# A change to a kernel

A Trainium2 kernel in raw Bass. Each change is traced through the code before it is run; then its result is given, and at the end why.

## The inputs

From the reference program:

~~~python
kernel_name = 'mk_gnn_preln_d4_gnn_r8_5c6352'
~~~

The reference program's inputs, by name, type and shape:

~~~text
x: float32 [3750, 256]
src: int32 [63750]
dst: int32 [63750]
edge_attr_64: float32 [63750, 64]
edge_type_8: int32 [63750]
L0_gnn_conv_weights: float32 [8, 4, 256, 64]
L0_gnn_attn_l: float32 [8, 4, 64]
L0_gnn_attn_r: float32 [8, 4, 64]
L0_gnn_h_bias: float32 [256]
L1_gnn_W: float32 [256, 10]
L1_gnn_bias: float32 [10]
L1_gnn_cluster_emb: float32 [10, 256]
L2_gnn_eps: float32 []
L2_gnn_ee_w1: float32 [64, 256]
L2_gnn_ee_b1: float32 [256]
L2_gnn_ee_w2: float32 [256, 256]
L2_gnn_ee_b2: float32 [256]
L2_gnn_w1: float32 [256, 1024]
L2_gnn_b1: float32 [1024]
L2_gnn_g1: float32 [1024]
L2_gnn_be1: float32 [1024]
L2_gnn_w2: float32 [1024, 1024]
L2_gnn_b2: float32 [1024]
L2_gnn_g2: float32 [1024]
L2_gnn_be2: float32 [1024]
L2_gnn_w3: float32 [1024, 256]
L2_gnn_b3: float32 [256]
L2_gnn_bn_g: float32 [256]
L2_gnn_bn_b: float32 [256]
L3_gnn_gamma: float32 [256]
L3_gnn_beta: float32 [256]
L3_gnn_W_l: float32 [256, 256]
L3_gnn_b_l: float32 [256]
L3_gnn_W_r: float32 [256, 256]
~~~

## The kernel

This version passes the check below. Parts that the changes do not touch are left out, as marked.

~~~python
from contextlib import ExitStack
import concourse.bass as bass
from concourse import mybir
P = 128
F32 = mybir.dt.float32
BF16 = mybir.dt.bfloat16
I32 = mybir.dt.int32
ALU = mybir.AluOpType
ACT = mybir.ActivationFunctionType
AX = mybir.AxisListType.X
DVE = mybir.EngineType.DVE
PE = mybir.EngineType.PE
BIG = 1e30
LN_EPS = 1e-5
class Steps:
    def __init__(self, eng, sem):
        self.eng, self.sem, self.n, self.u, self.per = eng, sem, 0, None, 0
    def __call__(self, ins):
        self.n += 1
        ins.then_inc(self.sem, 1)
        self.eng.wait_ge(self.sem, self.n if self.u is None else self.u * self.per + self.n)
    def enter(self, u, per):
        self.u, self.per, self.first = u, per, self.n
    def leave(self, trips):
        assert self.n - self.first == self.per, (self.n - self.first, self.per)
        self.n, self.u = self.first + trips * self.per, None
def gnn(nc, x, src, dst, edge_attr, edge_type, conv_w, attn_l, attn_r, h_bias, gcn_w, gcn_b, cluster,
        eps, ee_w1, ee_b1, ee_w2, ee_b2, w1, b1, g1, be1, w2, b2, g2, be2, w3, b3, bn_g, bn_b,
        gamma, beta, w_l, b_l, w_r, out):
    N, D = x.shape
    E = src.shape[0]
    R, H, _, DH = conv_w.shape
    RH = R * H
    K = gcn_w.shape[1]
    HID = w1.shape[1]
    ED = edge_attr.shape[1]
    KH = HID // P
    NT = -(-N // P)
    NJ = NT // 2
    NTAIL = N - (NT - 1) * P
    NPAD = NT * P
    LB, LT = 4, 125
    T = LB * LT
    IT = T // 10
    IL = IT // 2
    EFULL = E // P
    ETAIL = E - EFULL * P
    AW = NPAD + 40
    assert D == 2 * P and R * D == 2048 and NT % 2 == 0 and AW >= N + P and T * P >= E and EFULL == T - 2
    PAD_DST = 8000.0
    feat_d = nc.dram_tensor("feat_d", (NPAD, R * D), F32).ap()
    el_d = nc.dram_tensor("el_d", (NPAD, RH), F32).ap()
    y_d = nc.dram_tensor("y_d", (NPAD, K), F32).ap()
    h2_d = nc.dram_tensor("h2_d", (NPAD, D), F32).ap()
    h3_d = nc.dram_tensor("h3_d", (NPAD, D), F32).ap()
    rel_d = nc.dram_tensor("rel_d", (T * P,), BF16).ap()
    with ExitStack() as ctx:
        def sb(name, shape, dt=F32):
            return ctx.enter_context(nc.sbuf_tensor(name, shape, dt))
        def sem(name):
            return ctx.enter_context(nc.semaphore(name))
        PS = ctx.enter_context(nc.psum_tensor("PS", [P, 8, 512], F32))
        X = sb("X", [P, NT, D])
        ACC = sb("ACC", [P, 3, AW])
        HS = sb("HS", [P, 2, AW])
        SL = sb("SL", [P, 10, D])
        OHB = sb("OHB", [P, 1280])
        AL = sb("AL", [P, 2048])
        BG = sb("BG", [P, 15872])
        DREL = sb("DREL", [P, T + 5])
        IDXST = sb("IDXST", [P, T], I32)
        IDXS = sb("IDXS", [P, T], I32)
        BASE = sb("BASE", [1, T], I32)
        IX = sb("IX", [P, 2, 10], I32)
        IDENT = sb("IDENT", [P, P])
        IOTA = sb("IOTA", [P, P])
        IOTP = sb("IOTP", [P, 2])
        EPSC = sb("EPSC", [P, 1])
        W1A = sb("W1A", [ED + 1, D])
        EW2 = sb("EW2", [P, 2, D])
        GW = sb("GW", [P, 2, K])
        CE = sb("CE", [K, D])
        CW = sb("CW", [P, K])
        GB = sb("GB", [P, K])
        STAT = sb("STAT", [P, 2, 12])
        XST = sb("XST", [P, NT, 6])
        MV = sb("MV", [P, NT, 2])
        RS = sb("RS", [P, NT])
        NB = sb("NB", [P, NT])
        DG = sb("DG", [P, NT])
        COL = sb("COL", [P, 16])
        COL8 = sb("COL8", [P, 4, KH])
        SM = sb("SM", [P, 2, 8])
        YM = sb("YM", [P, 2, 8])
        REP = sb("REP", [LT, 2, LB, H])
        QEC = sb("QEC", [LT, 2, LB, H])
        QC = sb("QC", [LT, 4, LB])
        QI = sb("QI", [LT, 2, LB], I32)
        ALS = sb("ALS", [P, 2, 20])
        ONES = sb("ONES", [P, P])
        B2C, B1C, CSUM, CB2, SC2 = COL[:, 0:2], COL[:, 2:4], COL[:, 4:6], COL[:, 6:8], COL[:, 8:9]
        ACF = ACC[:, :, :].rearrange("p a n -> p (a n)")
        HSF = HS[:, :, :].rearrange("p a n -> p (a n)")
        SLF = SL[:, :, :].rearrange("p a n -> p (a n)")
        WALL = ACF[:, 0:4096].rearrange("p (c n) -> p c n", c=2)
        STAGE = ACF[:, 4096:8192].rearrange("p (i n) -> p i n", i=2)
        ATT = STAGE
        MF, MB, MFN, MBN = (ACF[0:LT, 8192 + 512 * i:8704 + 512 * i] for i in range(4))
        TF, STF = (ACF[0:LT, 10240 + 512 * i:10752 + 512 * i] for i in range(2))
        RELQ = ACF[0:LT, 11264:11520].bitcast(BF16)
        DI, SI, TI = (SLF[0:LT, 512 * i:512 * i + 512].bitcast(I32) for i in range(3))
        DF, SF = (SLF[0:LT, 1536 + 512 * i:2048 + 512 * i] for i in range(2))
        RELF = SLF[0:LT, 0:512]
        TM = HSF[:, 0:T * R].rearrange("p (t r) -> p t r", r=R)
        OHT = HSF[:, 4000:5280].bitcast(BF16).rearrange("p (h q e) -> p h q e", h=2, q=2)
        ELS = HSF[:, 6560:6560 + NT * RH].rearrange("p (t r) -> p t r", r=RH)
        EF, EB, EX = (HSF[0:LT, 2048 * i:2048 * i + 2048].rearrange("p (h n) -> p h n", h=H) for i in range(3))
        HT = BG[:, 0:2 * NPAD].rearrange("p (c n) -> p c n", c=2)
        SA = BG[:, 2 * NPAD:15872]
        ELA = SA[:, 0:T * H]
        FS, BS = (SA[0:LT, 5120 * i:5120 * i + 2048].rearrange("p (h n) -> p h n", h=H) for i in range(2))
        RB = SA[:, 6144:6784].bitcast(BF16).rearrange("p (h e) -> p h e", h=2)
        QR = SA[0:1, 6784:6784 + T].bitcast(I32)
        TMP = OHB[:, 0:10 * RH].rearrange("p (h n) -> p h n", h=2)
        ER = SA[:, 2048:2048 + NT * RH]
        ERB = ACF[:, 0:(NT + 1) * 3 * RH // 2].bitcast(BF16)
        AW_ = SA[:, 3072:3200].rearrange("p (c n) -> p c n", c=2)
        QE = QEC[:, :, :, :]
        ROWS = [HT[0:H, 0, 512 * i:512 * i + T + 1] for i in range(7)] + \
               [HT[0:H, 1, 512 * i:512 * i + T + 1] for i in range(7)]
        CF, CBK = ROWS[11:13]
        AR = OHB[:, 0:768].rearrange("p (i n) -> p i n", i=2)
        HR = OHB[:, 768:1280].rearrange("p (i n) -> p i n", i=2)
        HTR = BG[:, 15360:15872].rearrange("p (i c n) -> p i c n", i=2, c=2)
        HB = AL[:, 0:D]
        CSR = AL[:, D:2 * D].rearrange("p (c n) -> p c n", c=2)
        OH = OHB[:, :].rearrange("p (k n) -> p k n", k=10)
        EA = AL[:, 0:320].rearrange("p (k n) -> p k n", k=5)
        EAT = AL[0:ED + 1, 320:960].rearrange("p (k n) -> p k n", k=5)
        Y = AL[:, 960:960 + NT * K].rearrange("p (t k) -> p t k", k=K)
        HM = [BG[:, 15104:15616], AL[:, 1260:1772], BG[:, 15616:15872]]
        Z = AL[:, 1260:1260 + NT * K].rearrange("p (t k) -> p t k", k=K)
        ZM = AL[:, 1560:1560 + NT]
        SR = AL[:, 1590:1610].rearrange("p (i k) -> p i k", i=2)
        STR = AL[0:K, 1610:1866].rearrange("p (i n) -> p i n", i=2)
        W1S = BG[:, 0:2048].rearrange("p (c n) -> p c n", c=2)
        W2S = BG[:, 2048:10240].rearrange("p (c n) -> p c n", c=KH)
        W3S = BG[:, 10240:12288].rearrange("p (c n) -> p c n", c=KH)
        BR = [BG[:, 13312:14336], BG[:, 12288:13312]]
        SLOTS = [SL, BG[:, 10240:12800].rearrange("p (k n) -> p k n", k=10)]
        ELSL = SLF[:, 0:20 * H].rearrange("p (b k h) -> p b k h", b=2, k=10)
        B3R, GNR, BNR = (BG[:, 14336 + D * i:14336 + D * (i + 1)] for i in range(3))
        ZR = AL[:, :].rearrange("p (i n) -> p i n", i=2)
        H1T = SLF[:, 0:2048].rearrange("p (i c n) -> p i c n", i=2, c=KH)
        HIN = OHB[:, 0:512].rearrange("p (i c n) -> p i c n", i=2, c=2)
        H2R = OHB[:, 512:1024].rearrange("p (i n) -> p i n", i=2)
        WRAW = HSF[:, 0:1024].rearrange("p (w o n) -> p w o n", w=2, o=2)
        WLR = HSF[:, 1024:2048].rearrange("p (w c n) -> p w c n", w=2, c=2)
        HALL = BG[:, 0:NT * D].rearrange("p (t n) -> p t n", n=D)
        HR3 = AL[:, 0:2 * D].rearrange("p (i n) -> p i n", i=2)
        GMR, BTR, BLR = (HSF[:, 2048 + D * i:2048 + D * (i + 1)] for i in range(3))
        S = {}
        def s(name):
            if name not in S:
                S[name] = sem(name)
            return S[name]
        EDGE_ORDER = [[("sum", 0)], [("sum", 1), ("hidden", 0)], [("sum", 2)], [("sum", 3), ("hidden", 1)], [],
                      [("sum", 4), ("hidden", 2)], [("turn", 0)], [], [], []]
        gath = [sem(f"gathered{k}") for k in range(4)]
        def gathered(eng, g, w, b, h):
            eng.wait_ge(gath[2 * b + h], 5 * 16 * (IL * g + w + 1))
        def oh_count(g, u, h):
            return (2 * IT + 1) * (g - 1) + 2 * u + h + 1
        def mine(eng, ins, name, value):
            ins.then_inc(s(name), 1)
            eng.wait_ge(s(name), value)
        def pairs(eng, step=None, per=0):
            assert NJ % 3 == 0
            first = step.n if step else 0
            with eng.Fori(0, NJ // 3) as w:
                for b in range(3):
                    if step:
                        step.enter(3 * w + b, per)
                    yield 3 * w + b
                    if step:
                        assert step.n - first == per
                        step.n = first
            if step:
                step.n, step.u = first + NJ * per, None
        def rows_out(k, n):
            return 16 * (NJ * k + n + 1)
        def bc(ap, shape):
            return ap.broadcast_to(shape)
        def rows(d, t):
            return d[bass.ds(t * P, P), :]
        block = ctx.enter_context(nc.Block())
        @block.sync
        def _(sp):
            def load(dst_ap, src_ap, name):
                sp.dma_start(dst_ap, src_ap).then_inc(s(name), 16)
            def row(ap, n):
                return ap.partition_broadcast(n)
# ... lines 203 to 255 left out
            def edge_rows(par, u, last):
                sp.wait_ge(s("ea_used"), IT * par + u + 1)
                load(EA[:, 0:4, :], ea_even[:, bass.ds(5 * u, 4), par, :], "ea_in")
                if not last:
                    load(EA[:, 4:5, :], ea_even[:, bass.ds(5 * u + 4, 1), par, :], "ea_in")
                elif par == 0:
                    load(EA[0:ETAIL, 4, :], edge_attr[EFULL * P:E, :], "ea_in")
                else:
                    load(EA[:, 4, :], ea_even[:, 5 * u + 3, par, :], "ea_in")
            sp.wait_ge(s("f0_done"), NT + 2)
            with sp.Fori(0, IT - 1) as u:
                edge_rows(0, u, False)
            edge_rows(0, IT - 1, True)
            for j in pairs(sp):
                for i in range(2):
                    sp.wait_ge(s("n2_hr"), 2 * j + i + 1)
                    load(rows(h2_d, 2 * j + i), HR[:, i, :], f"rows_out{i}")
            with sp.Fori(0, IT - 1) as u:
                edge_rows(1, u, False)
            edge_rows(1, IT - 1, True)
# ... lines 276 to 282 left out
            for i in range(2):
                sp.wait_ge(s(f"m_y{i}"), NJ)
            for w, a in ((0, w_l), (1, w_r)):
                load(WRAW[:, w, :, :], a.rearrange("(o p) n -> p o n", p=P), "l3_in")
# ... lines 287 to 298 left out
            sp.wait_ge(s("o_ready"), NT)
            load(out[(NT - 1) * P:N, :], HR[0:NTAIL, 1, :], "rows_out1")
            for i in range(2):
                sp.wait_ge(s(f"rows_out{i}"), rows_out(2, NJ))
            sp.wait_ge(s("el_out"), 16)
            sp.wait_ge(s("y_out"), 16)
        @block.gpsimd
        def _(pool):
# ... lines 307 to 310 left out
            pool.iota(IOTA[:, :], pattern=[[1, P]], base=0, channel_multiplier=0,
                      allow_small_or_imprecise_dtypes=True).then_inc(s("const_ready"), 1)
            pool.iota(IOTP[:, :], pattern=[[P, 2]], base=0, channel_multiplier=1,
                      allow_small_or_imprecise_dtypes=True).then_inc(s("const_ready"), 1)
            def gather(g, table, width, idx):
                with pool.Fori(0, IL) as w:
                    step.enter(w, 2)
                    for b in range(2):
                        u = 2 * w + b
                        if g == 0:
                            pool.wait_ge(s("el_slots"), u + 1)
                        else:
                            pool.wait_ge(s("agg_ps"), T * (g - 1) + 10 * u + 10)
                        step(pool.tensor_copy(IX[:, b, :], idx[:, bass.ds(10 * u, 10)]))
                        pool.nop(nofuse=True)
                        for k in range(10):
                            pool.indirect_dma_start(
                                ELSL[:, b, k, :] if g == 0 else SLOTS[b][:, k, 0:width], None, table,
                                bass.IndirectOffsetOnAxis(ap=IX[:, b, k:k + 1], axis=0),
                            ).then_inc(gath[2 * b + k // 5], 16)
                    step.leave(IL)
            pool.wait_ge(s("idx_ready"), 2)
            pool.wait_ge(s("el_out"), 16)
            gather(0, el_d.rearrange("n (r h) -> (n r) h", r=R), H, IDXST)
            pool.wait_ge(s("el_slots"), IT + 2)
            pool.wait_ge(s("e_all"), 1)
            pool.memset(ACF[:, 0:8192], 0.0).then_inc(s("acc_zero"), 1)
            for i in range(2):
                pool.wait_ge(s(f"rows_out{i}"), rows_out(0, NJ))
            gather(1, feat_d.rearrange("n (r d) -> (n r) d", r=R), D, IDXST)
            pool.wait_ge(s("y_out"), 16)
            gather(2, y_d, K, IDXS)
            for i in range(2):
                pool.wait_ge(s(f"rows_out{i}"), rows_out(1, NJ))
            gather(3, h2_d, D, IDXS)
            for i in range(2):
                pool.wait_ge(s(f"m_y{i}"), NJ)
                pool.wait_ge(s(f"m_hin{i}"), NJ)
            pool.memset(ACC[:, 0:2, :], 0.0).then_inc(s("acc_zero"), 1)
            pool.wait_ge(s("h3_out"), 16 * (NT // 5))
            gather(4, h3_d, D, IDXS)
        @block.scalar
        def _(act):
            step = Steps(act, s("act_steps"))
            def rstd(l):
                act.wait_ge(s("norm_stats"), l + 1)
                act.activation(RS[:, :], MV[:, :, 1], ACT.Sqrt, bias=EPSC[:, 0:1]).then_inc(s("norm_sqrt"), 1)
                act.wait_ge(s("norm_scale"), l + 1)
            def norm_rows(l, used):
                rstd(l)
                for j in pairs(act):
                    for i in range(2):
                        t = 2 * j + i
                        for name, k, c in used:
                            act.wait_ge(s(name.format(i=i)), k(j, t))
                        act.activation(HR[:, i, :], X[:, bass.ds(t, 1), :], ACT.Relu, scale=RS[:, bass.ds(t, 1)],
                                       bias=NB[:, bass.ds(t, 1)]).then_inc(s(f"n{l}_hr"), 1)
            def norm_ring(l):
                rstd(l)
                for t in range(NT):
                    if t >= 10:
                        act.wait_ge(s(("n0_tp", "n1_used")[l]), t - 9)
                    act.activation(SL[:, t % 10, :], X[:, t, :], ACT.Relu, scale=RS[:, t:t + 1],
                                   bias=NB[:, t:t + 1]).then_inc(s(f"n{l}_hr"), 1)
            norm_ring(0)
            act.wait_ge(s("small_in"), 16 * 15)
            act.activation(B1C, B1C, ACT.Relu).then_inc(s("b1_relu"), 1)
            act.sem_inc(s("el_slots"), 2)
            with act.Fori(0, IL) as w:
                for b in range(2):
                    for h in range(2):
                        gathered(act, 0, w, b, h)
                    act.activation(ELA[:, bass.ds(10 * (2 * w + b) * H, 10 * H)].rearrange("p (k h) -> p k h", h=H),
                                   ELSL[:, b, :, :], ACT.Copy).then_inc(s("el_slots"), 1)
            act.wait_ge(s("e_ps"), 1)
            step(act.activation(EF, PS[0:LT, 0:H, 0:LB * P], ACT.Copy))
            act.activation(EB, PS[0:LT, 0:H, 0:LB * P], ACT.Copy).then_inc(s("e_sb"), 1)
            act.wait_ge(s("e_shift"), 1)
            act.activation(EX, EX, ACT.Exp).then_inc(s("e_exp"), 1)
            act.wait_ge(s("e_exp"), 1)
            act.activation(EF, EX, ACT.Copy).then_inc(s("x_sb"), 1)
            act.activation(EB, EX, ACT.Copy).then_inc(s("x_sb"), 1)
            act.wait_ge(s("alpha_ps"), 1)
            step(act.activation(AL[:, 0:T * H].rearrange("p (b t h) -> p b h t", b=LB, h=H),
                                PS[:, 0:LB, 0:LT * H].rearrange("p b (h t) -> p b h t", h=H), ACT.Copy))
            with act.Fori(0, IL) as w:
# ... lines 397 to 408 left out
                step.leave(IL)
            def take_columns(name, used, planes, parts):
                for j in pairs(act):
                    for i in range(2):
                        t = 2 * j + i
                        act.wait_ge(s(used), t + 1)
                        act.activation(AR[0:parts, i, 0:planes * P].rearrange("p (a n) -> p a n", a=planes),
                                       ACC[0:parts, 0:planes, bass.ds(t * P, P)], ACT.Copy).then_inc(s(name), 1)
            act.wait_ge(s("added"), T + 10)
            take_columns("f0_ar", "f0_tp", 3, P)
            act.wait_ge(s("f0_done"), NT + 2)
            act.activation(DG[:, :], DG[:, :], ACT.Sqrt, bias=1.0).then_inc(s("dg_sqrt"), 1)
            norm_ring(1)
            def edge_hidden(par):
                with act.Fori(0, IT) as u:
                    n = IT * par + u
                    act.wait_ge(s("ea_used"), n + 2)
                    act.activation(EAT[0:ED, 0:4, :], PS[0:ED, 2, :].rearrange("p (k n) -> p k n", k=4), ACT.Copy)
                    act.activation(EAT[0:ED, 4, :], PS[0:ED, 3, 0:P], ACT.Copy).then_inc(s("ea_t"), 1)
                    for q in range(3):
                        act.wait_ge(s("hid_ps"), 3 * n + q + 1)
                        act.activation(HM[q], PS[:, 4 + q, 0:512 if q < 2 else D], ACT.Relu).then_inc(s("hid_ready"), 1)
            edge_hidden(0)
            act.wait_ge(s("added"), 2 * T + 10)
            take_columns("f1_ar", "f1_tp", 1, K)
            act.wait_ge(s("z_shift"), 1)
            act.activation(Z, Z, ACT.Exp).then_inc(s("z_exp"), 1)
            act.wait_ge(s("z_soft"), 1)
            for j in pairs(act):
                for i in range(2):
                    t = 2 * j + i
                    act.wait_ge(s("g1_tp"), t + 1)
                    act.activation(SR[:, i, :], Z[:, bass.ds(t, 1), :], ACT.Copy).then_inc(s("g1_sr"), 1)
                for i in range(2):
                    t = 2 * j + i
                    act.wait_ge(s("g1_tp"), t + 3)
                    act.wait_ge(s("g1_mm"), t + 1)
                    act.activation(STR[:, i, :], PS[0:K, 2 + i, 0:P], ACT.Copy).then_inc(s("g1_st"), 1)
            norm_rows(2, [("n2_tp", lambda j, t: t + 1, 0), ("rows_out{i}", lambda j, t: rows_out(1, j), 0)])
            edge_hidden(1)
            def hidden_norm(i, j, l):
                n = 2 * j + l + 1
                act.wait_ge(s(f"m_var{i}"), n)
                act.activation(SM[:, i, 2:3], SM[:, i, 1:2], ACT.Sqrt, bias=EPSC[:, 0:1]).then_inc(s(f"m_sqrt{i}"), 1)
                act.wait_ge(s(f"m_scale{i}"), n)
                act.activation(ZR[:, i, :], ZR[:, i, :], ACT.Identity, scale=SM[:, i, 3:4],
                               bias=SM[:, i, 4:5]).then_inc(s(f"m_z{i}"), 1)
            def hidden_relu(i, j, l):
                act.wait_ge(s(f"m_t{i}"), 2 * j + l + 1)
                for c in range(KH):
                    last = act.activation(H1T[:, i, c, :], PS[:, 4 + 2 * i + c // 4, (c % 4) * P:(c % 4 + 1) * P],
                                          ACT.Relu, scale=COL8[:, 2 * l, c:c + 1], bias=COL8[:, 2 * l + 1, c:c + 1])
                last.then_inc(s(f"m_h{i}"), 1)
            def dense_pair(j, more):
# ... lines 463 to 471 left out
                for i in range(2):
                    act.wait_ge(s(f"y_var{i}"), j + 1)
                    act.activation(YM[:, i, 2:3], YM[:, i, 1:2], ACT.Sqrt, bias=EPSC[:, 0:1]).then_inc(s(f"y_sqrt{i}"), 1)
            hidden_norm(0, 0, 0)
            with act.Fori(0, NJ - 1) as j:
# ... lines 477 to 489 left out
            with act.Fori(0, NJ) as j:
                for i in range(2):
                    t = 2 * j + i
                    act.wait_ge(s("n3_tp"), t + 1)
                    act.activation(HR3[:, i, :], HALL[:, bass.ds(t, 1), :], ACT.Copy).then_inc(s("n3_hr"), 1)
        @block.tensor
        def _(pe):
            def turn(out_ap, in_ap, k):
                return pe.transpose(out_ap, in_ap, IDENT[0:k, 0:k])
            pe.sem_inc(s("agg_ps"), 20)
# ... lines 500 to 508 left out
            pe.wait_ge(s("prep_used"), 1)
            def norm_turn(l, t, i):
                pe.wait_ge(s(f"n{l}_hr"), t + 1)
                turn(PS[:, i, 0:P], HR[:, i, 0:P], P)
                turn(PS[:, i, P:D], HR[:, i, P:D], P).then_inc(s(f"n{l}_tp"), 1)
            def turn_ring(l, t):
                pe.wait_ge(s(f"n{l}_hr"), t + 1)
                if t >= 4:
                    pe.wait_ge(s(f"n{l}_ht"), t - 3)
                turn(PS[:, t % 4, 0:P], SL[:, t % 10, 0:P], P)
                turn(PS[:, t % 4, P:D], SL[:, t % 10, P:D], P).then_inc(s(f"n{l}_tp"), 1)
            pe.wait_ge(s("aw_ready"), 1)
            for t in range(NT + 2):
                if t < NT:
# ... lines 523 to 607 left out
                def net_turn(v, sums):
                    pe.wait_ge(s("ea_in"), 32 * (v + 1))
                    pe.wait_ge(s("hs_added"), sums + 1)
                    pe.nop(nofuse=True)
                    for kk in range(5):
                        last = turn(PS[0:ED, 2 + kk // 4, (kk % 4) * P:(kk % 4 + 1) * P], EA[:, kk, :], P)
                    last.then_inc(s("ea_used"), 1)
                def hidden(v, q):
                    pe.wait_ge(s("ea_t"), v + 1)
                    for kk in range(2 * q, min(2 * q + 2, 5)):
                        last = pe.matmul(PS[:, 4 + q, (kk % 2) * D:(kk % 2 + 1) * D], EAT[:, kk, :], W1A[:, :],
                                         start=True, stop=True)
                    last.then_inc(s("hid_ps"), 1)
                def hidden_sum(u, v, kk, more):
                    m = 5 * v + kk
                    pe.wait_ge(s("hid_ready"), 3 * v + kk // 2 + 1)
                    pe.wait_ge(s("oh_ready"), oh_count(g, u, (2 * kk + par) // 5))
                    if kk == 1 and more:
                        pe.wait_ge(s("ea_t"), v + 2)
                    pe.wait_ge(s("hs_added"), m + (1 if kk == 0 else 0))
                    for c in range(2):
                        o = (kk % 2) * D + c * P
                        last = pe.matmul(PS[:, 7 - 4 * (kk % 2), c * P:(c + 1) * P], HM[kk // 2][:, o:o + P],
                                         OH[:, 2 * kk + par, :], start=True, stop=True)
                    last.then_inc(s("hs_ps"), 1)
# ... lines 633 to 688 left out
            for j in pairs(pe):
                for i in range(2):
                    t = 2 * j + i
                    pe.wait_ge(s("f1_ar"), t + 1)
                    pe.wait_ge(s("f1_done"), t + 1)
                    pe.nop(nofuse=True)
                    turn(PS[:, i, 0:K], AR[0:K, i, 0:P], K).then_inc(s("f1_tp"), 1)
            pe.sem_inc(s("g1_tp"), 2)
            pe.sem_inc(s("g1_mm"), 2)
            for j in pairs(pe):
                for i in range(2):
                    t = 2 * j + i
                    pe.wait_ge(s("g1_sr"), t + 1)
                    pe.nop(nofuse=True)
                    turn(PS[0:K, 2 + i, 0:P], SR[:, i, :], P).then_inc(s("g1_tp"), 1)
                for i in range(2):
                    t = 2 * j + i
                    pe.wait_ge(s("g1_st"), t + 1)
                    pe.wait_ge(s("g1_done"), t + 1)
                    pe.matmul(PS[:, 4 + i, 0:D], STR[:, i, :], CE[:, :], start=True, stop=True)\
                        .then_inc(s("g1_mm"), 1)
            pe.sem_inc(s("n2_tp"), 2)
            for j in pairs(pe):
                for i in range(2):
                    pe.wait_ge(s("n2_done"), 2 * j + i + 1)
                    norm_turn(2, 2 * j + i, i)
            edge_sums(3, 2, par=1)
            pe.wait_ge(s("mlp_in"), 16 * 6)
            pe.wait_ge(s("added"), 3 * T + 10)
            pe.wait_ge(s("hs_added"), T + 1)
            def edge_part(i, j):
                for f in range(2):
                    for c in range(2):
                        last = pe.matmul(PS[:, 2 * i, f * P:(f + 1) * P], EW2[:, c, f * P:(f + 1) * P],
                                         HS[:, c, bass.ds((2 * j + i) * P, P)], start=(c == 0), stop=(c == 1))
                last.then_inc(s(f"m_ee{i}"), 1)
            def dense(i, lhs, w, banks, width, to):
                kc = w.shape[1]
                for q in banks:
                    for c in range(kc):
                        last = pe.matmul(PS[:, to + q, 0:width], lhs[:, i, c, :], w[:, c, q * width:(q + 1) * width],
                                         start=(c == 0), stop=(c == kc - 1))
                return last
            def dense1(i, j):
                pe.wait_ge(s(f"m_hin{i}"), j + 1)
                dense(i, HIN, W1S, range(2), 512, 2 * i).then_inc(s(f"m_ps{i}"), 1)
            def dense2(i, j, q):
                pe.wait_ge(s(f"m_h{i}"), 2 * j + 1)
                last = dense(i, H1T, W2S, [q], 512, 2 * i)
                if q == 1:
                    last.then_inc(s(f"m_ps{i}"), 1)
            def dense3(i, j):
                pe.wait_ge(s(f"m_h{i}"), 2 * j + 2)
                dense(i, H1T, W3S, [0], D, 4 + 2 * i).then_inc(s(f"m_y{i}"), 1)
            def turn_hidden(i, j, l):
                pe.wait_ge(s(f"m_z{i}"), 2 * j + l + 1)
                if l == 0:
                    pe.wait_ge(s(f"m_out{i}"), j + 1)
                for c in range(KH):
                    last = turn(PS[:, 4 + 2 * i + c // 4, (c % 4) * P:(c % 4 + 1) * P], ZR[:, i, c * P:(c + 1) * P], P)
                last.then_inc(s(f"m_t{i}"), 1)
# ... lines 750 to 783 left out
            def self_turn(j):
                for i in range(2):
                    pe.wait_ge(s("n3_hr"), 2 * j + i + 1)
                    pe.nop(nofuse=True)
                    turn(PS[:, 2 + i, 0:P], HR3[:, i, 0:P], P)
                    turn(PS[:, 2 + i, P:D], HR3[:, i, P:D], P).then_inc(s("n3_tp"), 1)
            def self_product(j):
                for i in range(2):
                    pe.wait_ge(s("n3_ht"), 2 * j + i + 1)
                    pe.wait_ge(s("n3_done"), 2 * j + i + 1)
                    for c in range(2):
                        last = pe.matmul(PS[:, 4 + i, 0:D], HTR[:, i, c, :], WLR[:, 1, c, :],
                                         start=(c == 0), stop=(c == 1))
                    last.then_inc(s("n3_ps"), 1)
# ... lines 798 to 809 left out
        def _(dve):
# ... lines 811 to 848 left out
            def row_stats(of=X, ready=None):
                for t in range(NT):
                    if ready:
                        dve.wait_ge(s(ready), t + 1)
                    last = dve.bn_stats(XST[:, t, :], of[:, t, :])
                step(last)
                for t in range(NT):
                    last = dve.bn_aggr(MV[:, t, :], XST[:, t, :])
                step(last)
            def norm_scale(l):
                dve.engine_nop().then_inc(s("norm_stats"), 1)
                dve.wait_ge(s("norm_sqrt"), l + 1)
                step(dve.reciprocal(RS[:, :], RS[:, :]))
                stt(out=NB[:, :], in0=MV[:, :, 0], scalar=-1.0, in1=RS[:, :], op0=ALU.mult, op1=ALU.mult)\
                    .then_inc(s("norm_scale"), 1)
# ... lines 864 to 876 left out
            def take_turned(l, t):
                dve.wait_ge(s(f"n{l}_tp"), t + 1)
                cp(HT[:, :, t * P:(t + 1) * P], PS[:, t % 4, 0:D].rearrange("p (c n) -> p c n", c=2))\
                    .then_inc(s(f"n{l}_ht"), 1)
# ... lines 881 to 913 left out
            def dst_one_hot(u, h):
                dve.wait_ge(s(f"rb_in{h}"), 16 * (u + 1))
                step(ts(OHT[:, h, 0, :], RB[:, h, :], IOTP[:, 0:1], None, ALU.is_equal))
                mine(dve, ts(OHT[:, h, 1, :], RB[:, h, :], IOTP[:, 1:2], None, ALU.is_equal), "oht_ready", 2 * u + h + 3)
# ... lines 918 to 943 left out
            DFR, DLR, J, W, KF, KB, KFN, KBN, JN, SFR, SBR = ROWS[0:11]
# ... lines 945 to 959 left out
                def scans():
                    for h in range(H):
                        step(dve.tensor_tensor_scan(FS[:, h, :], mf, EF[:, h, :], none, op0, op1))
                        step(dve.tensor_tensor_scan(BS[:, h, ::-1], mb[:, ::-1], EB[:, h, ::-1], none, op0, op1))
# ... lines 964 to 993 left out
            def edge_adds(g, parts, planes, par=None, beside=None):
                def one_hot(u, h):
                    k = slice(5 * (h % 2), 5 * (h % 2) + 5)
                    mine(dve, tt(OH[:, k, :], bc(IOTA[:, :].unsqueeze(1), [P, 5, P]),
                                 bc(DREL[:, bass.ds(10 * u + 5 * h, 5)].unsqueeze(2), [P, 5, P]), ALU.is_equal),
                         "oh_ready", oh_count(g, u, h))
                def step_pair(w, beside=()):
                    for b in range(2):
                        u = 2 * w + b
                        one_hot(u, 1)
                        _, base = nc.values_load_multi_w_load_instructions(
                            BASE[:, bass.ds(10 * u, 10)], engines=[DVE], min_val=0, max_val=N,
                            skip_runtime_bounds_check_because="clamped to N when it was computed")
                        for k in range(10):
                            n = T * (g - 1) + 10 * u + k
                            dve.wait_ge(s("agg_ps"), n + 21)
                            dve.wait_ge(s("added"), n + 10)
                            a = ACC[0:parts, 0:planes, bass.ds(base[k], P)]
                            tt(a, a, PS[0:parts, k % 2, 0:planes * P].rearrange("p (a n) -> p a n", a=planes),
                               ALU.add).then_inc(s("added"), 1)
                            if (b, k) in beside:
                                beside[b, k](w)
                            for what, kk in EDGE_ORDER[k] if par is not None else []:
                                if what == "sum":
                                    m = 5 * (IT * par + u) + kk
                                    dve.wait_ge(s("hs_ps"), m + 1)
                                    dve.wait_ge(s("hs_added"), m + 1)
                                    a = HS[:, :, bass.ds(base[2 * kk + par], P)]
                                    hv = PS[:, 7 - 4 * (kk % 2), 0:D].rearrange("p (a n) -> p a n", a=2)
                                    tt(a, a, hv, ALU.add).then_inc(s("hs_added"), 1)
                            if k == 6:
                                one_hot(u, 2)
                one_hot(0, 0)
                if beside:
                    with dve.Fori(0, NJ) as w:
                        step_pair(w, beside)
                with dve.Fori(NJ if beside else 0, IL) as w:
                    step_pair(w)
                dve.wait_ge(s("added"), T * g + 10)
# ... lines 1033 to 1052 left out
            step(tt(Y, PS[:, 4, 0:NT * K].rearrange("p (t k) -> p t k", k=K), bc(CW[:, :].unsqueeze(1), [P, NT, K]),
                    ALU.add))
            tt(Y, Y, bc(DG[:, :].unsqueeze(2), [P, NT, K]), ALU.mult).then_inc(s("y_ready"), 1)
            dve.wait_ge(s("y_ready"), 1)
            step(dve.memset(ACC[0:K, 0, :], 0.0))
# ... lines 1058 to 1076 left out
            step(dve.tensor_reduce(ZM, Z, AX, ALU.add))
            step(dve.reciprocal(ZM, ZM))
            tt(Z, Z, bc(ZM.unsqueeze(2), [P, NT, K]), ALU.mult).then_inc(s("z_soft"), 1)
            dve.sem_inc(s("g1_done"), 2)
            for j in pairs(dve):
                for i in range(2):
                    t = 2 * j + i
                    dve.wait_ge(s("g1_mm"), t + 3)
                    xt = X[:, bass.ds(t, 1), :].rearrange("p a d -> p (a d)")
                    mine(dve, tt(xt, xt, PS[:, 4 + i, 0:D], ALU.add), "g1_done", t + 3)
            row_stats()
            norm_scale(2)
            dve.sem_inc(s("n2_done"), 2)
            for j in pairs(dve, step, 6):
                for i in range(2):
                    t = 2 * j + i
                    dve.wait_ge(s("n2_tp"), t + 3)
                    a = [ACC[:, c, bass.ds(t * P, P)] for c in range(3)]
                    for c in range(2):
                        step(ts(a[c], PS[:, i, c * P:(c + 1) * P], SC2, CB2[:, c:c + 1], ALU.mult, ALU.add))
                    step(stt(out=a[0], in0=a[2], scalar=B2C[:, 0:1], in1=a[0], op0=ALU.mult, op1=ALU.add))
                    mine(dve, stt(out=a[1], in0=a[2], scalar=B2C[:, 1:2], in1=a[1], op0=ALU.mult, op1=ALU.add),
                         "n2_done", t + 3)
            step(dve.memset(ACC[:, 0:2, NPAD:AW], 0.0))
            for i in range(2):
                dve.wait_ge(s(f"rows_out{i}"), rows_out(1, NJ))
            edge_adds(3, P, 2, par=1)
            dve.wait_ge(s("mlp_in"), 16 * 6)
            dve.wait_ge(s("hs_added"), T + 1)
# ... lines 1106 to 1108 left out
            def scalars(m, i, name, n):
                dve.wait_ge(s(name), n)
                step(dve.reciprocal(m[:, i, 3:4], m[:, i, 2:3]))
                return stt(out=m[:, i, 4:5], in0=m[:, i, 0:1], scalar=-1.0, in1=m[:, i, 3:4],
                           op0=ALU.mult, op1=ALU.mult)
            def dense_in(i, j):
                dve.wait_ge(s(f"m_ee{i}"), j + 1)
                mine(dve, tt(HIN[:, i, :, :], ACC[:, 0:2, bass.ds((2 * j + i) * P, P)],
                             PS[:, 2 * i, 0:D].rearrange("p (c n) -> p c n", c=2), ALU.add), f"m_hin{i}", j + 1)
            def hidden_stats(i, j, l):
                n = 2 * j + l + 1
                dve.wait_ge(s(f"m_ps{i}"), n)
                step(tt(ZR[:, i, :], PS[:, 2 * i:2 * i + 2, :].rearrange("p a n -> p (a n)"), BR[l], ALU.add))
                dve.nop(nofuse=True)
                dve.bn_stats(STAT[:, i, 0:6], ZR[:, i, 0:512])
                step(dve.bn_stats(STAT[:, i, 6:12], ZR[:, i, 512:1024]))
                dve.nop(nofuse=True)
                mine(dve, dve.bn_aggr(SM[:, i, 0:2], STAT[:, i, 0:12]), f"m_var{i}", n)
                mine(dve, scalars(SM, i, f"m_sqrt{i}", n), f"m_scale{i}", n)
# ... lines 1128 to 1143 left out
            def mean_factor(j):
                a = ACC[:, 2:3, bass.ds(2 * j * P, 2 * P)]
                step(ts(a, a, 1.0, None, ALU.max))
                dve.nop(nofuse=True)
                step(dve.reciprocal(a, a))
            def dense_pair(j, more):
                hidden_stats(1, j, 0)
                mean_factor(j)
                hidden_stats(0, j, 1)
                if more:
                    dense_in(0, j + 1)
                hidden_stats(1, j, 1)
                if more:
                    hidden_stats(0, j + 1, 0)
                    dense_in(1, j + 1)
                dense_out(0, j)
                dense_out(1, j)
# ... lines 1161 to 1184 left out
            def self_columns(j):
                for i in range(2):
                    t = 2 * j + i
                    dve.wait_ge(s("n3_tp"), t + 3)
                    mine(dve, cp(HTR[:, i, :, :], PS[:, 2 + i, 0:D].rearrange("p (c n) -> p c n", c=2)), "n3_ht", t + 1)
            def self_add(j):
                for i in range(2):
                    t = 2 * j + i
                    dve.wait_ge(s("n3_ps"), t + 1)
                    xt = X[:, bass.ds(t, 1), :].rearrange("p a d -> p (a d)")
                    mine(dve, tt(xt, xt, PS[:, 4 + i, 0:D], ALU.add), "n3_done", t + 3)
                    mine(dve, tt(xt, xt, BLR, ALU.add), "n3_x", t + 1)
            edge_adds(4, P, 2, beside={(0, 5): self_columns, (1, 2): self_add})
            dve.sem_inc(s("o_free"), 2)
            for j in pairs(dve):
# ... lines 1200 to 1204 left out
                for i in range(2):
                    t = 2 * j + i
                    dve.wait_ge(s("o_ps"), t + 3)
                    dve.wait_ge(s(f"rows_out{i}"), rows_out(2, j))
                    dve_out = tt(HR[:, i, :], X[:, bass.ds(t, 1), :].rearrange("p a d -> p (a d)"), PS[:, i, 0:D], ALU.add)
                    mine(dve, dve_out, "o_ready", t + 1)
                    dve.sem_inc(s("o_free"), 1)
_INS = ['x', 'src', 'dst', 'edge_attr_64', 'edge_type_8', 'L0_gnn_conv_weights', 'L0_gnn_attn_l', 'L0_gnn_attn_r',
# ... lines 1213 to 1216 left out
_OUTS = [((3750, 256), 'float32')]
def kernel(**inputs):
# ... lines 1219 to 1224 left out
    for name in _INS:
        a = _np.ascontiguousarray(inputs[name]).reshape(_np.shape(inputs[name]) or (1,))
        arrays[f"in_{name}_dram"] = a
        args.append(nc.dram_tensor(f"in_{name}_dram", a.shape, _mybir.dt.from_np(a.dtype), kind="ExternalInput").ap())
    for i, (shape, dtype) in enumerate(_OUTS):
        dt = _mybir.dt.from_np(_np.dtype(dtype))
        args.append(nc.dram_tensor(f"out_{i}_dram", shape, dt, kind="ExternalOutput").ap())
# ... lines 1232 to 1236 left out
~~~

## The check

Each version is built for the chip and then run in the instruction-level simulator with its race detector on. The run must end, and the outputs must be finite and agree with the reference within bounds. A version can fail by a data race, a semaphore race, a deadlock, NaN or inf, wrong values, a read of memory that it has not written, or a refusal by the build. The simulator fills memory that was never written with NaN and refuses most reads of bytes that still belong to an earlier tile.

## Change 1, to the kernel above

~~~diff
--- before.py
+++ after.py
@@ -148,6 +148,7 @@
         W3S = BG[:, 10240:12288].rearrange("p (c n) -> p c n", c=KH)
         BR = [BG[:, 13312:14336], BG[:, 12288:13312]]
         SLOTS = [SL, BG[:, 10240:12800].rearrange("p (k n) -> p k n", k=10)]
+        STRS = [SLF[0:K, 0:20 * P], BG[0:K, 10240:10240 + 10 * P]]
         ELSL = SLF[:, 0:20 * H].rearrange("p (b k h) -> p b k h", b=2, k=10)
         B3R, GNR, BNR = (BG[:, 14336 + D * i:14336 + D * (i + 1)] for i in range(3))
         ZR = AL[:, :].rearrange("p (i n) -> p i n", i=2)
@@ -187,6 +188,11 @@
                         step.n = first
             if step:
                 step.n, step.u = first + NJ * per, None
+        def ring_size(l):
+            return 20 if l == 2 else 10
+        def ring(l, t):
+            k = t % ring_size(l)
+            return SLOTS[k // 10][:, k % 10, :]
         def rows_out(k, n):
             return 16 * (NJ * k + n + 1)
         def bc(ap, shape):
@@ -266,10 +272,11 @@
             with sp.Fori(0, IT - 1) as u:
                 edge_rows(0, u, False)
             edge_rows(0, IT - 1, True)
-            for j in pairs(sp):
-                for i in range(2):
-                    sp.wait_ge(s("n2_hr"), 2 * j + i + 1)
-                    load(rows(h2_d, 2 * j + i), HR[:, i, :], f"rows_out{i}")
+            for q in range(NT // 5):
+                sp.wait_ge(s("n2_hr"), 5 * q + 5)
+                k = 5 * q % 10
+                load(h2_d[5 * q * P:5 * (q + 1) * P, :].rearrange("(t p) d -> p t d", p=P),
+                     SLOTS[q // 2 % 2][:, k:k + 5, :], "h2_out")
             with sp.Fori(0, IT - 1) as u:
                 edge_rows(1, u, False)
             edge_rows(1, IT - 1, True)
@@ -299,7 +306,7 @@
             sp.wait_ge(s("o_ready"), NT)
             load(out[(NT - 1) * P:N, :], HR[0:NTAIL, 1, :], "rows_out1")
             for i in range(2):
-                sp.wait_ge(s(f"rows_out{i}"), rows_out(2, NJ))
+                sp.wait_ge(s(f"rows_out{i}"), rows_out(1, NJ))
             sp.wait_ge(s("el_out"), 16)
             sp.wait_ge(s("y_out"), 16)
         @block.gpsimd
@@ -340,8 +347,8 @@
             gather(1, feat_d.rearrange("n (r d) -> (n r) d", r=R), D, IDXST)
             pool.wait_ge(s("y_out"), 16)
             gather(2, y_d, K, IDXS)
-            for i in range(2):
-                pool.wait_ge(s(f"rows_out{i}"), rows_out(1, NJ))
+            pool.wait_ge(s("h2_out"), 16 * (NT // 5))
+            pool.wait_ge(s("n2_tp"), NT)
             gather(3, h2_d, D, IDXS)
             for i in range(2):
                 pool.wait_ge(s(f"m_y{i}"), NJ)
@@ -356,21 +363,15 @@
                 act.wait_ge(s("norm_stats"), l + 1)
                 act.activation(RS[:, :], MV[:, :, 1], ACT.Sqrt, bias=EPSC[:, 0:1]).then_inc(s("norm_sqrt"), 1)
                 act.wait_ge(s("norm_scale"), l + 1)
-            def norm_rows(l, used):
-                rstd(l)
-                for j in pairs(act):
-                    for i in range(2):
-                        t = 2 * j + i
-                        for name, k, c in used:
-                            act.wait_ge(s(name.format(i=i)), k(j, t))
-                        act.activation(HR[:, i, :], X[:, bass.ds(t, 1), :], ACT.Relu, scale=RS[:, bass.ds(t, 1)],
-                                       bias=NB[:, bass.ds(t, 1)]).then_inc(s(f"n{l}_hr"), 1)
             def norm_ring(l):
                 rstd(l)
+                n = ring_size(l)
                 for t in range(NT):
-                    if t >= 10:
-                        act.wait_ge(s(("n0_tp", "n1_used")[l]), t - 9)
-                    act.activation(SL[:, t % 10, :], X[:, t, :], ACT.Relu, scale=RS[:, t:t + 1],
+                    if t >= n:
+                        act.wait_ge(s(("n0_tp", "n1_used", "n2_tp")[l]), t - n + 1)
+                    if l == 2 and t >= n and t % 5 == 0:
+                        act.wait_ge(s("h2_out"), 16 * ((t - n) // 5 + 1))
+                    act.activation(ring(l, t), X[:, t, :], ACT.Relu, scale=RS[:, t:t + 1],
                                    bias=NB[:, t:t + 1]).then_inc(s(f"n{l}_hr"), 1)
             norm_ring(0)
             act.wait_ge(s("small_in"), 16 * 15)
@@ -434,17 +435,12 @@
             act.wait_ge(s("z_shift"), 1)
             act.activation(Z, Z, ACT.Exp).then_inc(s("z_exp"), 1)
             act.wait_ge(s("z_soft"), 1)
-            for j in pairs(act):
-                for i in range(2):
-                    t = 2 * j + i
-                    act.wait_ge(s("g1_tp"), t + 1)
-                    act.activation(SR[:, i, :], Z[:, bass.ds(t, 1), :], ACT.Copy).then_inc(s("g1_sr"), 1)
-                for i in range(2):
-                    t = 2 * j + i
-                    act.wait_ge(s("g1_tp"), t + 3)
-                    act.wait_ge(s("g1_mm"), t + 1)
-                    act.activation(STR[:, i, :], PS[0:K, 2 + i, 0:P], ACT.Copy).then_inc(s("g1_st"), 1)
-            norm_rows(2, [("n2_tp", lambda j, t: t + 1, 0), ("rows_out{i}", lambda j, t: rows_out(1, j), 0)])
+            for q in range(-(-NT // 4)):
+                n = min(4, NT - 4 * q)
+                act.wait_ge(s("g1_tp"), q + 1)
+                act.activation(STRS[q // 5][:, (q % 5) * 4 * P:((q % 5) * 4 + n) * P], PS[0:K, q % 4, 0:n * P],
+                               ACT.Copy).then_inc(s("g1_st"), 1)
+            norm_ring(2)
             edge_hidden(1)
             def hidden_norm(i, j, l):
                 n = 2 * j + l + 1
@@ -515,8 +511,8 @@
                 pe.wait_ge(s(f"n{l}_hr"), t + 1)
                 if t >= 4:
                     pe.wait_ge(s(f"n{l}_ht"), t - 3)
-                turn(PS[:, t % 4, 0:P], SL[:, t % 10, 0:P], P)
-                turn(PS[:, t % 4, P:D], SL[:, t % 10, P:D], P).then_inc(s(f"n{l}_tp"), 1)
+                turn(PS[:, t % 4, 0:P], ring(l, t)[:, 0:P], P)
+                turn(PS[:, t % 4, P:D], ring(l, t)[:, P:D], P).then_inc(s(f"n{l}_tp"), 1)
             pe.wait_ge(s("aw_ready"), 1)
             for t in range(NT + 2):
                 if t < NT:
@@ -693,25 +689,24 @@
                     pe.wait_ge(s("f1_done"), t + 1)
                     pe.nop(nofuse=True)
                     turn(PS[:, i, 0:K], AR[0:K, i, 0:P], K).then_inc(s("f1_tp"), 1)
-            pe.sem_inc(s("g1_tp"), 2)
-            pe.sem_inc(s("g1_mm"), 2)
-            for j in pairs(pe):
-                for i in range(2):
-                    t = 2 * j + i
-                    pe.wait_ge(s("g1_sr"), t + 1)
-                    pe.nop(nofuse=True)
-                    turn(PS[0:K, 2 + i, 0:P], SR[:, i, :], P).then_inc(s("g1_tp"), 1)
-                for i in range(2):
-                    t = 2 * j + i
-                    pe.wait_ge(s("g1_st"), t + 1)
-                    pe.wait_ge(s("g1_done"), t + 1)
-                    pe.matmul(PS[:, 4 + i, 0:D], STR[:, i, :], CE[:, :], start=True, stop=True)\
-                        .then_inc(s("g1_mm"), 1)
-            pe.sem_inc(s("n2_tp"), 2)
-            for j in pairs(pe):
-                for i in range(2):
-                    pe.wait_ge(s("n2_done"), 2 * j + i + 1)
-                    norm_turn(2, 2 * j + i, i)
+            NQ = -(-NT // 4)
+            pe.wait_ge(s("z_soft"), 1)
+            for q in range(NQ + 1):
+                if q < NQ:
+                    if q >= 4:
+                        pe.wait_ge(s("g1_st"), q - 3)
+                    for t in range(4 * q, min(4 * q + 4, NT)):
+                        last = turn(PS[0:K, q % 4, (t % 4) * P:(t % 4 + 1) * P], Z[:, t, :], P)
+                    last.then_inc(s("g1_tp"), 1)
+                if q >= 1:
+                    pe.wait_ge(s("g1_st"), q)
+                    for t in range(4 * (q - 1), min(4 * q, NT)):
+                        if t >= 4:
+                            pe.wait_ge(s("g1_done"), t - 3)
+                        pe.matmul(PS[:, 4 + t % 4, 0:D], STRS[t // 20][:, (t % 20) * P:(t % 20 + 1) * P], CE[:, :],
+                                  start=True, stop=True).then_inc(s("g1_mm"), 1)
+            for t in range(NT):
+                turn_ring(2, t)
             edge_sums(3, 2, par=1)
             pe.wait_ge(s("mlp_in"), 16 * 6)
             pe.wait_ge(s("added"), 3 * T + 10)
@@ -852,6 +847,8 @@
                         dve.wait_ge(s(ready), t + 1)
                     last = dve.bn_stats(XST[:, t, :], of[:, t, :])
                 step(last)
+                row_means()
+            def row_means():
                 for t in range(NT):
                     last = dve.bn_aggr(MV[:, t, :], XST[:, t, :])
                 step(last)
@@ -1077,29 +1074,27 @@
             step(dve.tensor_reduce(ZM, Z, AX, ALU.add))
             step(dve.reciprocal(ZM, ZM))
             tt(Z, Z, bc(ZM.unsqueeze(2), [P, NT, K]), ALU.mult).then_inc(s("z_soft"), 1)
-            dve.sem_inc(s("g1_done"), 2)
-            for j in pairs(dve):
-                for i in range(2):
-                    t = 2 * j + i
-                    dve.wait_ge(s("g1_mm"), t + 3)
-                    xt = X[:, bass.ds(t, 1), :].rearrange("p a d -> p (a d)")
-                    mine(dve, tt(xt, xt, PS[:, 4 + i, 0:D], ALU.add), "g1_done", t + 3)
-            row_stats()
+            for t in range(NT + 1):
+                if t < NT:
+                    dve.wait_ge(s("g1_mm"), t + 1)
+                    tt(X[:, t, :], X[:, t, :], PS[:, 4 + t % 4, 0:D], ALU.add).then_inc(s("g1_done"), 1)
+                if t >= 1:
+                    dve.wait_ge(s("g1_done"), t)
+                    last = dve.bn_stats(XST[:, t - 1, :], X[:, t - 1, :])
+            step(last)
+            row_means()
             norm_scale(2)
-            dve.sem_inc(s("n2_done"), 2)
-            for j in pairs(dve, step, 6):
-                for i in range(2):
-                    t = 2 * j + i
-                    dve.wait_ge(s("n2_tp"), t + 3)
-                    a = [ACC[:, c, bass.ds(t * P, P)] for c in range(3)]
-                    for c in range(2):
-                        step(ts(a[c], PS[:, i, c * P:(c + 1) * P], SC2, CB2[:, c:c + 1], ALU.mult, ALU.add))
-                    step(stt(out=a[0], in0=a[2], scalar=B2C[:, 0:1], in1=a[0], op0=ALU.mult, op1=ALU.add))
-                    mine(dve, stt(out=a[1], in0=a[2], scalar=B2C[:, 1:2], in1=a[1], op0=ALU.mult, op1=ALU.add),
-                         "n2_done", t + 3)
+            for t in range(NT):
+                dve.wait_ge(s("n2_tp"), t + 1)
+                for c in range(2):
+                    last = ts(ACC[:, c, t * P:(t + 1) * P], PS[:, t % 4, c * P:(c + 1) * P], SC2, CB2[:, c:c + 1],
+                              ALU.mult, ALU.add)
+                last.then_inc(s("n2_ht"), 1)
+            dve.wait_ge(s("n2_ht"), NT)
+            for c in range(2):
+                step(stt(out=ACC[:, c, 0:NPAD], in0=ACC[:, 2, 0:NPAD], scalar=B2C[:, c:c + 1], in1=ACC[:, c, 0:NPAD],
+                         op0=ALU.mult, op1=ALU.add))
             step(dve.memset(ACC[:, 0:2, NPAD:AW], 0.0))
-            for i in range(2):
-                dve.wait_ge(s(f"rows_out{i}"), rows_out(1, NJ))
             edge_adds(3, P, 2, par=1)
             dve.wait_ge(s("mlp_in"), 16 * 6)
             dve.wait_ge(s("hs_added"), T + 1)
@@ -1205,7 +1200,7 @@
                 for i in range(2):
                     t = 2 * j + i
                     dve.wait_ge(s("o_ps"), t + 3)
-                    dve.wait_ge(s(f"rows_out{i}"), rows_out(2, j))
+                    dve.wait_ge(s(f"rows_out{i}"), rows_out(1, j))
                     dve_out = tt(HR[:, i, :], X[:, bass.ds(t, 1), :].rearrange("p a d -> p (a d)"), PS[:, i, 0:D], ALU.add)
                     mine(dve, dve_out, "o_ready", t + 1)
                     dve.sem_inc(s("o_free"), 1)
~~~

### Trace

1. The diff, in order.
 - New view STRS: SLF[0:K, 0:2560] and BG[0:K, 10240:11520].
 - ring_size/ring: a ring of 20 slots for l=2 over SL and BG[10240:12800].
 - SP: 30 pair stores of h2_d from HR become NT//5 stores from SLOTS on "h2_out". The final waits on rows_out become rows_out(1, NJ).
 - Pool: gather 3 waits on h2_out and n2_tp.
 - ACT: norm_rows goes, norm_ring serves l=2, and softmax columns are copied four tiles at a time into STRS.
 - PE: transposes of Z directly, PSUM banks 0-3; products in banks 4-7; turn_ring(2, t).
 - DVE: row_means is split out, X adds are unrolled, and the n2 stage is unrolled with "n2_ht".
 - Last hunk: the out wait becomes rows_out(1, j).

2. Sizes. out has 3750 rows, so N=3750, NT=30, NJ=15, NPAD=3840, NTAIL=38, T=500, IT=50, IL=25, AW=3880. SR in the old layout is AL[1590:1610] with i=2, so K=10. Z is AL[1260:1560].

3. STRS bounds. SL is [P,10,256], so SLF has 2560 columns and 20·P=2560 fits exactly. The second view is 1280 columns. Tiles 0..19 go to the first and 20..29 to the second. ACT: q=0..7, q//5=0 for q 0-4 (columns q·512..q·512+512, ending 2560), and 1 for q=5,6,7 (columns 0, 512, 1024; the last has n=2, ending 1280). PE reads STRS[t//20] at (t%20)·128; t=20 gives index 1 column 0, which is q=5. These agree.

4. Who else uses those bytes? SL and BG[10240:12800] are the slots of gathers. Gather 2 (y_d, width K) fills SLOTS[b][:, k, 0:K]; its data is consumed by PE under agg_ps. Is the first STRS write after all gather-2 reads? ACT writes only after g1_tp>=1, which PE issues after z_soft, after DVE's Z work, after DVE's wait "added" >= 2T+10 and f1. Each aggregation add waits on agg_ps, so all PE reads precede. The gather DMAs had landed before PE read them. Closed by `dve.wait_ge(s("agg_ps"), n + 21)`.
 HM[0] is BG[15104:15616], HM[2] is BG[15616:15872], HM[1] is AL[1260:1772]; none meets BG[10240:12800]. HT is BG[0:7680] and HTR 15360 on. SA starts at 7680; its users ELA, FS, BS, RB, QR, ER and AW_ belong to stage 1. W3S loads go to BG[10240:12288] and BR to 12288:14336: these loads sit in left-out SP lines, partly 276-282 after edge_rows(1), as the passing code's SLOTS for gather 3 also occupy that range through IT steps. SP reaches 276 only after `edge_rows(1, IT - 1, True)`, which waits ea_used for par 1, later than the h2 stores in SP's own order. Whatever those lines load, it comes behind the wait for ea_used >= 2·IT, so after edge_sums(3) has begun; n2 work is over by then.

5. HM[1] against Z. edge_hidden(0) on ACT writes AL[1260:1772]; all its reads by PE precede f1. edge_hidden(1) comes after norm_ring(2) and writes HM[1] after hid_ps, which PE issues after its Z transposes. EA and EAT are AL[0:960], away from Z at 1260. Meanwhile SP's edge_rows(1) waits on ea_used, unchanged in order. Z reads are closed by PE order plus hid_ps, with the matmul semaphores attached to in-order matmuls.

6. PE Z loop. NQ=8. Previous user of PS banks 0,1 is f1_tp transposes read by DVE with f1_done; of bank 2 edge transposes and of banks 3 and 4-7 hidden work. Y uses PS[:,4]; the Z scores come from left-out lines before z_soft, and PE waits z_soft>=1, which DVE signals after its own earlier reads. Do those DVE reads complete before z_soft? The Z chain consumes them through stepped ops, and DVE is strict FIFO. ACT's reads of banks 4-6 in edge_hidden(0) fed hid_ready, on which hidden_sum waits. EAT reads of banks 2,3 fed ea_t, on which hidden waits. So free.
 q=0: tiles 0-3 into bank 0 in 4 column blocks, [K,128] each at partition 0; in_ Z[:, t, :] is [128,10], out [10,128], identity 128. Legal, as the former SR transpose was. g1_tp=1 after four. q=1: bank 1, then g1_st>=1, matmuls t=0..3 into banks 4-7. At q=2 matmuls t=4..7 wait g1_done >= t-3 = 1..4. At q=4 bank 0 reuse waits g1_st>=1. Last: q=8 handles t=28,29 with g1_st>=8 and g1_done>=25, 26. ACT q waits g1_tp >= q+1. No cycle: DVE needs only g1_mm.
 Are g1_tp, g1_mm and g1_done used elsewhere with the old primed counts? The old sem_incs of 2 on g1_tp, g1_mm and g1_done all go with their loops; the remaining printed code does not name them. Closed.

7. DVE X loop. t=0 waits g1_mm>=1, adds, g1_done=1; t=1 add; wait g1_done>=1, bn_stats(0). t=30: wait g1_done>=30, bn_stats(29). bn_stats of tile t-1 follows a completion wait. step(last) waits for the last bn_stats; DVE FIFO as before in row_stats. row_means writes MV, steps, as row_stats did. But is `row_means` defined before row_stats runs? It is a sibling nested def within `_`, called later, so found. X as [P,NT,D]: X[:, t, :] and PS[:, bank, 0:256] both [128,256]. Legal, one PSUM input.
 XST previous reads by bn_aggr are stepped. Good.

8. norm_ring(2) on ACT. rstd(2) waits norm_stats>=3. norm_scale(2) increments norm_stats through engine_nop, as for l=0,1; norm_sqrt and norm_scale counts are 3. Writes SLOTS[0][:,0..9], then SLOTS[1]. Do these overwrite STRS while PE still reads? norm_scale is after g1_mm>=30 seen by DVE, so all matmuls are done. Does ACT's chain see it: norm_stats follows on DVE. Closed. ACT's own STRS writes were read after g1_st.
 t=20: waits n2_tp>=1, and t%5==0 so h2_out >= 16·((0)//5+1)=16. t=25: n2_tp>=6, h2_out>=32. Tiles 20-24 overwrite slots 0-4, stored by q=0; tiles 25-29 overwrite slots 5-9, stored by q=1. Is the value 16 an unambiguous count with several stores in flight on one semaphore?

9. Following that. SP issues q=0 after n2_hr>=5, q=1 after >=10, q=2 after >=15, q=3 after >=20, q=4, q=5. All on "h2_out". Nothing between them waits for the earlier store, so q=0 to q=3 may be in flight together. ACT at t=20 waits h2_out>=16. The Trainium skill's DMA page states that with two DMAs in flight sharing one semaphore a wait can pass before the first has landed, because engines finish independently. In that reading, ACT's write of slot 0 is not ordered after store 0's reads. That would be the semaphore race of C, provided the checker models increments so finely. Does the passing code use the same shape? Its printed edge_rows and gather loops issue several DMAs on one semaphore: gath[...] waits only for 5·16·(n) totals, where the next lot is gated by consumption; h3_out is awaited in Pool at the total 16·(NT//5). ea_in is issued only after ea_used, so each lot is complete before the next. rows_out{i} alternates, with a HR slot wait between. rb_in{h} is split per half. This kernel therefore consistently keeps intermediate waits unambiguous, by semaphores per slot. The left-out h3 stores are 16·(NT//5), whose total is awaited; whether intermediate waits exist there is not printed.

10. Test the ambiguity with the gating. Store 2 is issued when n2_hr>=15, by ACT's own progress, with no link to h2_out. At the ACT wait for 16, n2_hr is 20 and stores 0..3 may all be outstanding: up to 64 increments available, of which any 16 meet the wait. At t=25 the wait for 32 can be met by stores 0..3 in any mix. Does another wait before t=20 order store 0 before store 1's issue? SP's loop holds only `sp.wait_ge(s("n2_hr"), 5 * q + 5)`, so no. Same-queue order does not help: the skill says completion is not FIFO per issuing engine. The final Pool wait, 16·6=96, is the total and unambiguous.

11. Remaining places. SP rearrange: h2_d rows 640q..640q+640 as [128,5,256]; SLOTS[q//2%2] for q=0,1→0; 2,3→1; 4,5→0; k=0 or 5. Matches ring.
 turn_ring(2,t): waits n2_hr, n2_ht>=t-3 and uses banks t%4; banks 0-3 previously read by ACT for STRS, ordered through n2_hr. n2_tp is no longer primed; Pool waits NT=30, fine. DVE n2: last ts of the two carries n2_ht; FIFO completion, then wait n2_ht>=30. Then stt over [128,3840] in place with exact overlap, ACC plane 2 as in1's partner.
 gather 3 overwrites slots after h2_out=96 and n2_tp=30. rows_out(2→1): removed 15 stores per i, and the totals follow.

12. Weighing. Values, bounds, PSUM banks and liveness hold. The one fault is the partial-count wait on h2_out at t=20 and t=25, where increments of stores 0 to 3 can meet the value 16 or 32 with nothing ordering them. It does not depend on a particular schedule to be detectable as an ambiguous wait. If the checker accepts counted waits on one queue, nothing else stands in the way. The forecast is a failure as a semaphore race.

Verdict before the run: it fails with a semaphore race (chance of passing: 30 in 100).

### Result

The version failed with a semaphore race.

~~~text
SemaphoreRace: Activation (I-1499) waits for semaphore $130 h2_out >= 16, which can be met by SP (I-262) (incremented it to 16) and also by SP (I-264) (incremented it to 32): on hardware the wait may pass after either.
~~~

## Trying a fix

Steps 9 and 10 found it: Activation's `h2_out >= 16` can be met by SP I-262 or I-264. Each of four ring slices gets its own semaphore, keeping stores overlapped. Separately, `net_turn` likely reaches banks 2 and 3 before DVE reads tiles 26 and 27; PE needs `n2_ht >= NT`.

~~~diff
--- before.py
+++ after.py
@@ -277,5 +277,5 @@
                 k = 5 * q % 10
                 load(h2_d[5 * q * P:5 * (q + 1) * P, :].rearrange("(t p) d -> p t d", p=P),
-                     SLOTS[q // 2 % 2][:, k:k + 5, :], "h2_out")
+                     SLOTS[q // 2 % 2][:, k:k + 5, :], f"h2_out{q % 4}")
             with sp.Fori(0, IT - 1) as u:
                 edge_rows(1, u, False)
@@ -348,5 +348,6 @@
             pool.wait_ge(s("y_out"), 16)
             gather(2, y_d, K, IDXS)
-            pool.wait_ge(s("h2_out"), 16 * (NT // 5))
+            for k in range(4):
+                pool.wait_ge(s(f"h2_out{k}"), 16 * len(range(k, NT // 5, 4)))
             pool.wait_ge(s("n2_tp"), NT)
             gather(3, h2_d, D, IDXS)
@@ -371,5 +372,5 @@
                         act.wait_ge(s(("n0_tp", "n1_used", "n2_tp")[l]), t - n + 1)
                     if l == 2 and t >= n and t % 5 == 0:
-                        act.wait_ge(s("h2_out"), 16 * ((t - n) // 5 + 1))
+                        act.wait_ge(s(f"h2_out{t % n // 5}"), 16 * (t // n))
                     act.activation(ring(l, t), X[:, t, :], ACT.Relu, scale=RS[:, t:t + 1],
                                    bias=NB[:, t:t + 1]).then_inc(s(f"n{l}_hr"), 1)
@@ -708,4 +709,5 @@
             for t in range(NT):
                 turn_ring(2, t)
+            pe.wait_ge(s("n2_ht"), NT)
             edge_sums(3, 2, par=1)
             pe.wait_ge(s("mlp_in"), 16 * 6)
~~~

Stores 4 and 5 reuse `h2_out0` and `h2_out1` only after `n2_hr` reaches 25 and 30, behind Activation's waits for 16. Pool awaits totals 32, 32, 16 and 16. The added PE wait needs only DVE's 30 increments, so it closes no cycle. Three further semaphores raise the count past number 130, well below 256, the core's total, of which some are reserved. Left-out users of the reused banks and slots remain the main risk. Chance of passing: 85 in 100.

The patched version passed the check.

The run confirms that no ambiguous count remains; the patched version was not run on a chip. The split cures the fault and keeps the stores overlapped. The PE wait was not tested alone, and its "likely" rests on left-out calls; it holds the start of `edge_sums(3)` until DVE's last bank reads. The forecast's "past number 130, well below 256" takes `h2_out`'s number $130 for a total, which is not printed.

## Why change 1 failed

The Trainium skill's DMA page decides the case: sixteen engine completions of different DMAs can fill one count, and completion is not FIFO per issuing engine. In the starting kernel `rows_out{i}` was per slot, and ACT waited for the previous store before refilling `HR`, so one store was in flight per semaphore.

On a chip. A run could go wrong: ACT could overwrite slots 0 to 4 while store 0 still reads them, leaving wrong rows in `h2_d`. Not run there.

The trace in hindsight. Steps 9 and 10 decided it, by the mechanism the message reports. Step 10's list of stores for t=25 is one short: "can be met by stores 0..3 in any mix". ACT has then issued tiles 0 to 24, so `n2_hr` can be 25, which also releases store 4: five stores, 80 increments. Step 12 repeats "stores 0 to 3" for 16 and 32; that list is complete for 16 only.

Step 12's "PSUM banks" hold was not established. `turn_ring(2, 29)` requires only `n2_ht` >= 26, so DVE may still have to read tiles 26 to 29 in banks 2, 3, 0 and 1 when `edge_sums(3)` begins. The printed `net_turn` writes banks 2 and 3 after waits on `ea_in` and `hs_added` only. Its call order is left out, and no run settles whether the failing version had a race there; the patched version orders those reads first.

Step 4 leaned on left-out SP loads. The first result settles the ambiguity raised at the end of step 8.

To carry over. When one-store-per-slot DMAs become several stores in flight on one semaphore, check each wait for less than the total: a later store's increment is safe if it is ordered after that wait, or after the increments that the wait counts. If it is ordered after neither, order the later store so, or give it another semaphore; a semaphore may be reused for any store that is so ordered.
